# A change to a kernel

A Trainium2 kernel in raw Bass. Each change is traced through the code before it is run; then its result is given, and at the end why.

## The inputs

The reference program's inputs, by name, type and shape:

~~~text
x: float32 [32, 32, 128]
ctx_1024: float32 [32, 257, 128]
L0_xattn_wq: float32 [128, 128]
L0_xattn_bq: float32 [128]
L0_xattn_wk: float32 [128, 128]
L0_xattn_bk: float32 [128]
L0_xattn_wv: float32 [128, 128]
L0_xattn_bv: float32 [128]
L0_xattn_wo: float32 [128, 128]
L0_xattn_bo: float32 [128]
L0_attn_WA: float32 [128, 128]
L0_attn_WB: float32 [128, 128]
L0_attn_WAf: float32 [128, 128]
L0_attn_WBf: float32 [128, 128]
L0_attn_w1: float32 [1, 128]
L0_attn_w2: float32 [1, 128]
L0_attn_b: float32 [1]
L0_attn_Wc: float32 [1, 128]
L0_ffn_gate_kernel: float32 [128, 8]
L0_ffn_w0: float32 [8, 128, 512]
L0_ffn_w1: float32 [8, 128, 512]
L0_ffn_wo: float32 [8, 512, 128]
~~~

## The kernel

This version passes the check below. Parts that the changes do not touch are left out, as marked.

~~~python
from contextlib import ExitStack
import concourse.bass as bass
from concourse import mybir
F32 = mybir.dt.float32
F32R = mybir.dt.float32r
BF16 = mybir.dt.bfloat16
I32 = mybir.dt.int32
U32 = mybir.dt.uint32
ALU = mybir.AluOpType
ACT = mybir.ActivationFunctionType
AX = mybir.AxisListType
B, SQ, D = 32, 32, 128
SKV = 257
KEYS = 256
H, HD = 16, 8
G, J = 4, 4
TOK = B * SQ
NT = TOK // 128
BPT = 128 // SQ
E, F, FC = 8, 512, 4
HALF = TOK // 2
HT = NT // 2
TOPK = 2
SLOT_TILES = (TOPK * TOK + E * 127) // 128
SLOT_BUFS = 6
Y_BUFS = 4
LATE = 2
STORED = SLOT_TILES - LATE
TABLE_ROWS = TOPK * TOK
ROW = D + 2
EPS = 1e-5
Q_SCALE = float(HD) ** -0.5
W_Q, W_K, W_V, W_O, W_B, W_BF = (slice(n * D, (n + 1) * D) for n in range(6))
V_BQ, V_BK, V_BV, V_W1, V_W2, V_B = (slice(n, n + 1) for n in range(6))
KV_BUFS, CTX_BUFS = 4, 3
HEAD_GROUPS = ((0, 1), (1, 4), (4, 6), (6, 8))
LATE_TILES = (4, 8)
def build(nc, x, ctx_keys, ctx_last, weights, vectors, rows, gate, w01, wo, out):
    with ExitStack() as stack:
        def sb(name, shape, dt=F32):
            return stack.enter_context(nc.sbuf_tensor(name, shape, dt))
        def sem(name):
            return stack.enter_context(nc.semaphore(name))
# ... lines 44 to 51 left out
        ident = sb("ident", [128, 128])
# ... lines 53 to 96 left out
        before = sb("before", [128, 128], BF16)
        ones = sb("ones", [128, 128], BF16)
        expert_before = sb("expert_before", [128, E, E])
        tile_starts = sb("tile_starts", [128, E])
        tile_no = sb("tile_no", [128, SLOT_TILES])
        square = sb("square", [128, E, E])
        n_tiles = sb("n_tiles", [128, E])
        first_tile = sb("first_tile", [128, E])
        end_tile = sb("end_tile", [128, E])
        slot = sb("slot", [128, NT, E])
        slot_of = sb("slot_of", [128, TOPK, NT])
        slot_at = sb("slot_at", [128, TOPK, NT], U32)
# ... lines 109 to 113 left out
        row_in_tile = sb("row_in_tile", [128, 2, TOPK * NT, SLOT_TILES], BF16)
        at_slot = sb("at_slot", [128, TOPK * NT, 128], BF16)
        slot_row = sb("slot_row", [128, SLOT_TILES], U32)
        tile_after = sb("tile_after", [1, SLOT_TILES, E])
        tile_expert_f = sb("tile_expert_f", [1, SLOT_TILES])
        tile_expert = sb("tile_expert", [1, SLOT_TILES], I32)
        rows_tok = sb("rows_tok", [128, NT, TOPK, ROW])
        empty_row = sb("empty_row", [128, ROW])
        w01_sb = sb("w01_sb", [128, E, 2, F])
        wo_sb = sb("wo_sb", [128, E, FC, D])
        table_loader = sb("table_loader", [128, 1])
        slot_sb = [sb(f"slot_sb{n}", [128, ROW]) for n in range(SLOT_BUFS)]
        slot_meta = sb("slot_meta", [128, SLOT_TILES, 2])
        slot_ft = [sb(f"slot_ft{n}", [128, 128]) for n in range(2)]
        silu_sb = [sb(f"silu_sb{n}", [128, F]) for n in range(2)]
        w01_now = [sb(f"w01_now{n}", [128, 2, F]) for n in range(2)]
        hid_ft = [sb(f"hid_ft{n}", [128, FC, 128]) for n in range(2)]
        y_sb = [sb(f"y_sb{n}", [128, D]) for n in range(Y_BUFS)]
        y_row = [sb(f"y_row{n}", [128, 1], U32) for n in range(Y_BUFS)]
# ... lines 133 to 138 left out
        planes = nc.dram_tensor("planes", (TOPK * TOK, D), F32).ap()
        table = nc.dram_tensor("table", (TABLE_ROWS + 1, ROW), F32).ap()
        bank = [stack.enter_context(nc.psum_tensor(f"bank{n}", [128, 512], F32)) for n in range(8)]
# ... lines 142 to 149 left out
        expert_in, table_stored = sem("expert_in"), sem("table_stored")
# ... lines 151 to 162 left out
        slot_turned, slot_ft_ready, gate_half_done, up_half_done, silu_ready, hid_ready = (
            sem(n) for n in ("slot_turned", "slot_ft_ready", "gate_half_done", "up_half_done",
                             "silu_ready", "hid_ready"))
        meta_kept = sem("meta_kept")
        token_no_ready, zero_ready, planes_cleared, late_at_ready, late_spread = (
            sem(n) for n in ("token_no_ready", "zero_ready", "planes_cleared", "late_at_ready", "late_spread"))
        gate_w_ready, up_w_ready, y_done, y_ready = (
            sem(n) for n in ("gate_w_ready", "up_w_ready", "y_done", "y_ready"))
        pool_step, dve_step = sem("pool_step"), sem("dve_step")
        consts_ready, xbo_ready, blocks_ready = (
            sem(n) for n in ("consts_ready", "xbo_ready", "blocks_ready"))
# ... lines 174 to 185 left out
                             "gamma_ready", "u_x1_ready"))
        logits_done, top_ready, top_w_ready, chosen_ready, ranks_done = (
            sem(n) for n in ("logits_done", "top_ready", "top_w_ready", "chosen_ready", "ranks_done"))
        empty_ready, twin_ready, tile_expert_ready, x2_ready = (
            sem(n) for n in ("empty_ready", "twin_ready", "tile_expert_ready", "x2_ready"))
        in_tile_ready, row_in_tile_ready, at_slot_ready, slot_row_done, slot_row_ready = (
            sem(n) for n in ("in_tile_ready", "row_in_tile_ready", "at_slot_ready", "slot_row_done", "slot_row_ready"))
        block = stack.enter_context(nc.Block())
        def tile(t):
            return slice(t * 128, (t + 1) * 128)
        def half(n):
            return slice(n * HALF, (n + 1) * HALF)
        def half_tiles(n):
            return slice(n * HT, (n + 1) * HT)
        def half_batches(n):
            return slice(n * B // 2, (n + 1) * B // 2)
        def mixed(n, t):
            return bank[(6, 4)[n] + t // 2][:, (D + 1) * (t % 2):(D + 1) * (t % 2 + 1)]
        def y_stores(s):
            return 16 * (s // Y_BUFS + 1)
        def late_step(b):
            i = LATE_TILES[0] + (b - 1) // 2
            if b < 1 or i >= LATE_TILES[1]:
                return None, None
            return ("turn", "queries")[(b - 1) % 2], i
        def slot_loads(s):
            return 16 * (s // SLOT_BUFS + 1)
        @block.sync
        def _(sp):
            sp.dma_start(x_tok[:, 0, :], x[tile(0), :]).then_inc(x_in[0], 16)
            sp.dma_start(vec_sb[:], vectors).then_inc(vec_in, 16)
            sp.dma_start(x_tok[:, 1:NT, :], x[128:TOK, :].rearrange("(t p) d -> p t d", p=128)).then_inc(x_in[1], 16)
            sp.dma_start(ctx_sb[0][:, 1:BPT, :], ctx_keys[:, 1:BPT, :]).then_inc(ctx_in[0], 16)
            for i in range(1, CTX_BUFS):
                sp.dma_start(ctx_sb[i][:], ctx_keys[:, BPT * i:BPT * (i + 1), :]).then_inc(ctx_in[i], 16)
            sp.dma_start(row_sb[:], rows.partition_broadcast(128)).then_inc(row_in, 16)
            sp.dma_start(gate_sb[:], gate).then_inc(gate_in, 16)
            sp.wait_ge(empty_ready, 1)
            sp.dma_start(table[TABLE_ROWS:TABLE_ROWS + 1, :], empty_row[0:1, :]).then_inc(table_stored, 16)
            sp.wait_ge(zero_ready, 1)
            sp.dma_start(w01_sb[:, 0, :, :], w01[0]).then_inc(expert_in, 16)
            sp.dma_start(wo_sb[:, 0, :, :], wo[0]).then_inc(expert_in, 16)
            for i in range(1, B // BPT):
                if i >= CTX_BUFS:
                    sp.wait_ge(kv_done, BPT * (i - CTX_BUFS + 1))
                    sp.dma_start(ctx_sb[i % CTX_BUFS][:], ctx_keys[:, BPT * i:BPT * (i + 1), :]
                                 ).then_inc(ctx_in[i % CTX_BUFS], 16)
                sp.dma_start(w01_sb[:, i, :, :], w01[i]).then_inc(expert_in, 16)
                sp.dma_start(wo_sb[:, i, :, :], wo[i]).then_inc(expert_in, 16)
            for c in range(TOPK):
                sp.dma_start(planes[TOK * c:TOK * (c + 1), :].rearrange("(p t) d -> p t d", t=NT),
                             zero_rows[:].unsqueeze(1).to_broadcast([128, NT, D])).then_inc(planes_cleared, 16)
            for c in range(TOPK):
                if c == 1:
                    sp.wait_ge(twin_ready, 2)
                sp.wait_ge(top_w_ready, c + 1)
                sp.dma_start(table[TOK * c:TOK * (c + 1), :].rearrange("(t p) r -> p t r", p=128),
                             rows_tok[:, :, c, :]).then_inc(table_stored, 16)
            for s in range(STORED - Y_BUFS, STORED):
                sp.wait_ge(y_stored[s % Y_BUFS], y_stores(s))
            for n in range(2):
                for c in range(TOPK):
                    sp.dma_start(planes_sb[c][:, half_tiles(n), :],
                                 planes[TOK * c:TOK * (c + 1), :].rearrange("(p t) d -> p t d", t=NT)[:, half_tiles(n), :]
                                 ).then_inc(plane_in[TOPK * n + c], 16)
            for n in range(2):
                sp.wait_ge(sum_ready, n + 1)
                sp.dma_start(out[half(n), :].rearrange("(t p) d -> p t d", p=128), out_sb[:, half_tiles(n), :]
                             ).then_inc(out_done, 16)
            sp.wait_ge(out_done, 16 * 2)
        @block.gpsimd
        def _(pool):
            steps = [0]
            def own(ins):
                steps[0] += 1
                ins.then_inc(pool_step, 1)
                pool.wait_ge(pool_step, steps[0])
# ... lines 263 to 271 left out
            def head_inverse_roots(n):
                pool.wait_ge(head_var, n + 1)
                t = slice(*HEAD_GROUPS[n])
                if n >= 2:
                    own(pool.tensor_tensor(rstd[:, t], var_eps[:, t], minus_half[:, t], ALU.pow))
                else:
                    own(pool.tensor_tensor(rstd[:, t], var_eps[:, t], minus_half[:, t], ALU.pow))
                    pool.tensor_tensor(shift[:, t], minus_mean[:, t], rstd[:, t], ALU.mult).then_inc(head_shift, 1)
            def late_normalise(i):
                pool.tensor_scalar(norm_tok[:, i, :], x_tok[:, i, :], mean_var[:, i, 0:1], rstd[:, i:i + 1],
                                   ALU.subtract, ALU.mult).then_inc(late_normed, 1)
            own(pool.memset(minus_half[:], -0.5))
            own(pool.memset(ident[:], 0.0))
            pool.affine_select(out=ident[:], in_=ident[:], compare_op=ALU.not_equal, fill=1.0, base=0,
                               pattern=[[-1, 128]], channel_multiplier=1).then_inc(consts_ready, 1)
            own(pool.memset(head_block[:], 1.0))
            own(pool.affine_select(out=head_block[:], in_=head_block[:], compare_op=ALU.is_ge, fill=0.0,
                                   base=0, pattern=[[-HD, H]], channel_multiplier=1))
            pool.affine_select(out=head_block[:], in_=head_block[:], compare_op=ALU.is_ge, fill=0.0,
                               base=HD - 1, pattern=[[HD, H]], channel_multiplier=-1).then_inc(blocks_ready, 1)
            head_inverse_roots(0)
            head_inverse_roots(1)
            def expert_constants():
# ... lines 295 to 297 left out
                pool.affine_select(out=head_rows[:], in_=head_rows[:], compare_op=ALU.is_ge, fill=0.0,
                                   base=SQ - 1, pattern=[[SQ, J], [0, HD]], channel_multiplier=-1).then_inc(blocks_ready, 1)
                pool.iota(expert_no[:], [[1, E]], base=0, channel_multiplier=0,
                          allow_small_or_imprecise_dtypes=True).then_inc(consts_ready, 1)
                pool.memset(zero_rows[:], 0.0).then_inc(zero_ready, 1)
                own(pool.memset(empty_row[:], 0.0))
                pool.memset(empty_row[:, D + 1:ROW], float(TOPK * TOK)).then_inc(empty_ready, 1)
                pool.iota(rows_tok[:, :, :, D + 1], [[1, NT], [TOK, TOPK]], base=0, channel_multiplier=NT,
                          allow_small_or_imprecise_dtypes=True).then_inc(consts_ready, 1)
                pool.iota(token_no[:], [[1, NT], [NT, 128]], base=0, channel_multiplier=0,
                          allow_small_or_imprecise_dtypes=True).then_inc(token_no_ready, 1)
                pool.iota(tile_starts[:], [[128, E]], base=0, channel_multiplier=0,
                          allow_small_or_imprecise_dtypes=True).then_inc(consts_ready, 1)
                pool.iota(tile_no[:], [[1, SLOT_TILES]], base=0, channel_multiplier=0,
                          allow_small_or_imprecise_dtypes=True).then_inc(consts_ready, 1)
                pool.iota(row_back[:, 0, :, :], [[-TOK, TOPK], [-128, NT]], base=TABLE_ROWS - 128, channel_multiplier=0,
                          allow_small_or_imprecise_dtypes=True)
                pool.iota(row_back[:, 1, :, :], [[0, TOPK], [0, NT]], base=128, channel_multiplier=-1,
                          allow_small_or_imprecise_dtypes=True).then_inc(consts_ready, 1)
                pool.iota(slot_nos[:], [[1, 128]], base=0, channel_multiplier=0,
                          allow_small_or_imprecise_dtypes=True).then_inc(consts_ready, 1)
                pool.memset(ones[:], 1.0).then_inc(consts_ready, 1)
                own(pool.memset(before[:], 1.0))
                own(pool.memset(expert_before[:], 1.0))
                pool.affine_select(out=before[:], in_=before[:], compare_op=ALU.is_gt, fill=0.0, base=0,
                                   pattern=[[1, 128]], channel_multiplier=-1).then_inc(consts_ready, 1)
                pool.affine_select(out=expert_before[:], in_=expert_before[:], compare_op=ALU.is_gt, fill=0.0,
                                   base=0, pattern=[[1, E], [-1, E]], channel_multiplier=0).then_inc(consts_ready, 1)
            def gate_columns(m):
                pool.wait_ge(vec_in, 16)
                if m < 2:
                    pool.tensor_copy(turn_gate[m][:, 0:D], ident[:])
                    pool.tensor_copy(turn_gate[m][:, D:D + 1], vec_sb[:, (V_W1, V_W2)[m]]).then_inc(turn_gate_ready, 1)
                else:
                    pool.memset(turn_gate[2][:, D:D + 1], 0.0)
                    pool.tensor_scalar(turn_gate[2][:, 0:D], ident[:], -1.0, None, ALU.mult).then_inc(turn_gate_ready, 1)
            def residual(i):
                pool.wait_ge(row_in, 16)
                pool.wait_ge(x_in[min(i, 1)], 16)
                pool.tensor_tensor(x1_tok[:, i, :], x_tok[:, i, :], row_sb[:, 0, :], ALU.add).then_inc(xbo_ready, 1)
            def last_key(b):
                if b >= KV_BUFS:
                    pool.wait_ge(scores_done, G * (b - KV_BUFS + 1))
                pool.tensor_copy(kv_sb[b % KV_BUFS][:, 0, KEYS:SKV], k_last[:, b:b + 1]).then_inc(k_last_ready, 1)
# ... lines 342 to 353 left out
            def keep_last(b):
                pool.wait_ge(probs_ready, G * (b + 1))
                pool.tensor_copy(sum_last[:, 1, b, :], p_sb[b % 2][:, :, KEYS]).then_inc(last_kept, 1)
            def add_heads(b):
                pool.wait_ge(o_masked_ready, b + 1)
                m, h = o_masked[b % 2], o_half[b % 2]
                pool.tensor_tensor(h[:], m[:, 0:2, :], m[:, 2:4, :], ALU.add).then_inc(o_half_ready, 1)
                pool.wait_ge(o_half_ready, b + 1)
                pool.tensor_tensor(o_ft[:, SQ * b:SQ * (b + 1)], h[:, 0, :], h[:, 1, :], ALU.add).then_inc(o_added, 1)
            def spread_scales(i):
                pool.wait_ge(scales_ready, i + 1)
                if i >= 1:
                    pool.wait_ge(spread_done, i)
                shape = [128, 2 * BPT * G, SQ]
                pool.tensor_tensor(scale_rows[:].rearrange("p s k g q -> p (s k g) q"),
                                   scales[:].rearrange("p s n -> p (s n)").unsqueeze(2).to_broadcast(shape),
                                   query_ident[:].unsqueeze(1).to_broadcast(shape), ALU.mult).then_inc(scale_rows_ready, 1)
# ... lines 371 to 409 left out
            def gather(s):
                pool.indirect_dma_start(slot_sb[s % SLOT_BUFS][:], None, table,
                                        bass.IndirectOffsetOnAxis(slot_row[:, s:s + 1], 0)
                                        ).then_inc(slot_in[s % SLOT_BUFS], 16)
# ... lines 414 to 441 left out
        def _(act):
            def normalise(nth, src, dst):
                act.wait_ge(shift_ready, nth)
                for t in range(HT):
                    last = act.activation(dst[:, t, :], src[:, t, :], ACT.Identity, scale=rstd[:, t:t + 1],
                                          bias=shift[:, t:t + 1])
                last.then_inc(normed[0], 1)
            def features(nth, src_bank):
                act.wait_ge(norm_turned, 2 * nth - 1)
                act.activation(norm_ft[:, half(0)], src_bank[:], ACT.Copy).then_inc(norm_ft_ready[0], 1)
# ... lines 452 to 456 left out
            def head_normalise(n):
                act.wait_ge(head_shift, n + 1)
                for t in range(*HEAD_GROUPS[n]):
                    last = act.activation(norm_tok[:, t, :], x_tok[:, t, :], ACT.Identity, scale=rstd[:, t:t + 1],
                                          bias=shift[:, t:t + 1])
                last.then_inc(head_normed[n], 1)
            def head_features(n, src):
                act.wait_ge(head_turned, n + 1)
                t = slice(128 * HEAD_GROUPS[n][0], 128 * HEAD_GROUPS[n][1])
                act.activation(norm_ft[:, t], src, ACT.Copy).then_inc(head_ft_ready, 1)
# ... lines 467 to 472 left out
            def softmax(b):
                if b >= 2:
                    act.wait_ge(pt_done, 2 * (b - 1))
                    act.wait_ge(last_kept, b - 1)
                for g in range(G):
                    act.wait_ge(max_ready, G * b + g + 1)
                    act.activation(p_sb[b % 2][:, g, :], s_bank[g][:, 0:SKV], ACT.Exp, bias=neg_max[b % 2][:, g:g + 1],
                                   accum_out=sum_last[:, 0, b, g:g + 1]).then_inc(probs_ready, 1)
            def turned(b):
                for t in range(2):
                    act.wait_ge(pt_done, 2 * b + t + 1)
                    if b >= 2:
                        act.wait_ge(pv_done, b - 1)
                    act.activation(pt_sb[b % 2][:, t, :], pt_bank[t][:], ACT.Copy).then_inc((pt0_ready, pt1_ready)[t], 1)
# ... lines 487 to 496 left out
            for n in range(2):
                act.wait_ge(mix_done, 2 * n + 1)
                act.activation(xf_ft[:, half_batches(n), 1:SQ], bank[n][:].rearrange("p (b q) -> p b q", q=SQ)[:, :, 1:SQ],
                               ACT.Copy).then_inc(xf_ready, 1)
            for n in range(2):
                act.wait_ge(mix_turned, n + 1)
# ... lines 503 to 513 left out
            act.activation(table_loader[:], minus_half[:, 0:1], ACT.Silu)
            def slot_features(s):
                act.wait_ge(slot_turned, s + 1)
                if s >= 2:
                    act.wait_ge(up_half_done, s - 1)
                act.activation(slot_ft[s % 2][:], bank[7][:, 0:128], ACT.Copy).then_inc(slot_ft_ready, 1)
            def gate_weights(s):
                expert = act.value_load(tile_expert[0:1, s:s + 1], min_val=0, max_val=E - 1)
                if s >= 2:
                    act.wait_ge(gate_half_done, s - 1)
                act.activation(w01_now[s % 2][:, 0, :], w01_sb[:, bass.ds(expert, 1), 0, :].rearrange("p e f -> p (e f)"),
                               ACT.Copy).then_inc(gate_w_ready, 1)
            act.wait_ge(expert_in, 32 * E)
            act.wait_ge(tile_expert_ready, 1)
            gate_weights(0)
            slot_features(0)
            for s in range(SLOT_TILES):
                if s + 1 < SLOT_TILES:
                    slot_features(s + 1)
                act.wait_ge(gate_half_done, s + 1)
                if s >= 2:
                    act.wait_ge(hid_ready, s - 1)
                act.activation(silu_sb[s % 2][:], bank[s % 2][:], ACT.Silu).then_inc(silu_ready, 1)
                if s + 1 < SLOT_TILES:
                    gate_weights(s + 1)
        @block.tensor
        def _(pe):
            def keep_clock_up(products, free_bank):
                for _ in range(products):
                    pe.matmul(free_bank[:], ident[:], w_sb[:, 0:512], start=True, stop=True)
            def turn(nth, n, src, dst):
                pe.wait_ge(normed[n], nth)
                for t in range(HT):
                    last = pe.transpose(dst[:, tile(t)], src[:, HT * n + t, :], ident[:])
                last.then_inc(norm_turned, 1)
            def keep_warm(products):
                for _ in range(products):
                    pe.matmul(bank[3][:, 0:128], ident[:], ident[:], start=True, stop=True)
            def head_turn(n, dst):
                pe.wait_ge(head_normed[n], 1)
                first = HEAD_GROUPS[n][0]
                for t in range(*HEAD_GROUPS[n]):
                    last = pe.transpose(dst[:, tile(t - first)], norm_tok[:, t, :], ident[:])
                last.then_inc(head_turned, 1)
            def head_queries(n, dst):
                pe.wait_ge(head_ft_ready, n + 1)
                t = slice(128 * HEAD_GROUPS[n][0], 128 * HEAD_GROUPS[n][1])
                pe.matmul(dst, w_sb[:, W_Q], norm_ft[:, t], start=True, stop=True).then_inc(head_q_done, 1)
            def keys_values(b):
                if b >= 1:
# ... lines 564 to 588 left out
            def turn_probs(b):
                pe.wait_ge(probs_ready, G * (b + 1))
                for t in range(2):
                    if b >= 1:
                        pe.wait_ge((pt0_ready, pt1_ready)[t], b)
                    for g in range(G):
                        last = pe.transpose(pt_bank[t][:, tile(g)], p_sb[b % 2][:, g, tile(t)], ident[:])
                    last.then_inc(pt_done, 1)
            def spread(i):
                pe.wait_ge(scale_rows_ready, i + 1)
                for g in range(G):
                    last = pe.matmul(o_bank[SQ * g:SQ * (g + 1), 128:128 + 2 * 128], head_rows[:].rearrange("p j d -> p (j d)"),
                                     scale_rows[:, :, :, g, :], start=True, stop=True)
                last.then_inc(spread_done, 1)
# ... lines 603 to 651 left out
            def output_product(n):
                pe.wait_ge(att_ready, HT * (n + 1))
                for t in range(HT):
                    last = pe.matmul(bank[2 + n][:, tile(t)], att_ft[:, tile(HT * n + t)], w_sb[:, W_O],
                                     start=True, stop=True)
                last.then_inc(wo_done, 1)
# ... lines 658 to 715 left out
            def turn_slots(s):
                pe.wait_ge(slot_in[s % SLOT_BUFS], slot_loads(s))
                if s >= 1:
                    pe.wait_ge(slot_ft_ready, s)
                pe.transpose(bank[7][:, 0:128], slot_sb[s % SLOT_BUFS][:, 0:D], ident[:]).then_inc(slot_turned, 1)
            def half_hidden(s, m):
                if m == 0:
                    pe.wait_ge(slot_ft_ready, s + 1)
                pe.wait_ge((gate_w_ready, up_w_ready)[m], s + 1)
                if s >= 2:
                    pe.wait_ge((silu_ready, hid_ready)[m], s - 1)
                for c in range(FC):
                    last = pe.matmul(bank[2 * m + s % 2][:, tile(c)], w01_now[s % 2][:, m, tile(c)], slot_ft[s % 2][:],
                                     start=True, stop=True)
                last.then_inc((gate_half_done, up_half_done)[m], 1)
            def project(s):
                pe.wait_ge(hid_ready, s + 1)
                if s >= 1:
                    pe.wait_ge(y_ready, s)
                for c in range(FC):
                    last = pe.matmul(bank[5][:, 0:D], hid_ft[s % 2][:, c, :],
                                     wo_sb[:, bass.ds(expert[s], 1), c, :].rearrange("p e d -> p (e d)"),
                                     start=(c == 0), stop=(c == FC - 1))
                last.then_inc(y_done, 1)
            def spread_late(s):
                pe.wait_ge(late_at_ready, s - STORED + 1)
                pe.wait_ge(y_ready, s + 1)
                for n in range(2):
                    for t in range(HT):
                        last = pe.matmul(bank[(4, 6)[n]][:, tile(t)], late_at[s - STORED][:, HT * n + t, :],
                                         y_sb[s % Y_BUFS][:], start=False, stop=(s == SLOT_TILES - 1), skip_group_check=True)
                    last.then_inc(late_spread, 1)
            pe.wait_ge(tile_expert_ready, 1)
            pe.wait_ge(expert_in, 32 * E)
            expert = {}
            def load_expert(s):
                expert[s] = pe.value_load(tile_expert[0:1, s:s + 1], min_val=0, max_val=E - 1)
            load_expert(0)
            turn_slots(0)
            for s in range(SLOT_TILES):
                half_hidden(s, 0)
                if s + 1 < SLOT_TILES:
                    load_expert(s + 1)
                if s + 1 < SLOT_TILES:
                    turn_slots(s + 1)
                half_hidden(s, 1)
                if s >= 1:
                    project(s - 1)
                if s > STORED:
                    spread_late(s - 1)
            project(SLOT_TILES - 1)
            spread_late(SLOT_TILES - 1)
        @block.vector
        def _(dve):
            steps = [0]
            def own(ins):
                steps[0] += 1
                ins.then_inc(dve_step, 1)
                dve.wait_ge(dve_step, steps[0])
# ... lines 775 to 785 left out
            def normalise(nth, src, dst):
                dve.wait_ge(rstd_ready, nth)
                for t in range(HT, NT):
                    last = dve.tensor_scalar(dst[:, t, :], src[:, t, :], mean_var[:, t, 0:1],
                                             rstd[:, t:t + 1], ALU.subtract, ALU.mult)
                last.then_inc(normed[1], 1)
            def features(nth, src_bank):
                dve.wait_ge(norm_turned, 2 * nth)
                dve.tensor_copy(norm_ft[:, half(1)], src_bank[:]).then_inc(norm_ft_ready[1], 1)
# ... lines 795 to 817 left out
            def head_query_rows():
                dve.wait_ge(head_q_done, 2)
                dve.tensor_scalar(q_ft[:, 128:512], o_bank[:, 0:384], vec_sb[:, V_BQ], Q_SCALE, ALU.add, ALU.mult
                                  ).then_inc(head_q_ready, 1)
# ... lines 822 to 844 left out
            def keys_values(b):
                dve.wait_ge(kv_done, b + 1)
                if b >= KV_BUFS:
                    dve.wait_ge(pv_done, b - KV_BUFS + 1)
                dve.tensor_tensor(kv_sb[b % KV_BUFS][:, :, 0:KEYS], kv_bank[:].rearrange("p (s k) -> p s k", s=2), kv_bias[:],
                                  ALU.add).then_inc(kv_ready, 1)
# ... lines 851 to 873 left out
            def scale_last(i):
                dve.wait_ge(spread_done, i + 1)
                dve.wait_ge(kl_ready, 1)
                shape = [128, BPT, SQ]
                dve.tensor_tensor(last_part[:].rearrange("p (k q) -> p k q", q=SQ),
                                  o_bank[:, 256:384].rearrange("p (k q) -> p k q", q=SQ),
                                  v_last[:, BPT * i:BPT * (i + 1)].unsqueeze(2).to_broadcast(shape), ALU.mult)
            def scale_keys(i):
                dve.wait_ge(o_added, BPT * (i + 1))
                dve.tensor_tensor(keys_part[:], o_bank[:, 128:256], o_ft[:, tile(i)], ALU.mult).then_inc(spread_read, 1)
            def finish_tile(i):
                dve.wait_ge(spread_read, i + 1)
                dve.scalar_tensor_tensor(out=att_ft[:, tile(i)], in0=last_part[:], scalar=vec_sb[:, V_BV],
                                         in1=keys_part[:], op0=ALU.add, op1=ALU.add).then_inc(att_ready, 1)
# ... lines 888 to 921 left out
            for n in range(2):
# ... lines 923 to 928 left out
                last.then_inc(x2_ready, 1)
                dve.wait_ge(x2_ready, n + 1)
                statistics(n, x2_tok)
            normalise(2, x2_tok, rows_tok[:, :, 0, 0:D])
# ... lines 933 to 949 left out
            own(last)
            dve.tensor_tensor(chosen[:], pick[:, 0, :, :], pick[:, 1, :, :], ALU.add).then_inc(chosen_ready, 1)
            ee = [128, E, E]
            dve.wait_ge(ranks_done, 1)
            own(dve.tensor_tensor(square[:], bank[7][:, 128:128 + E].unsqueeze(2).to_broadcast(ee),
                                  tile_starts[:].unsqueeze(1).to_broadcast(ee), ALU.is_gt))
            own(dve.tensor_reduce(n_tiles[:], square[:], AX.X, ALU.add))
            own(dve.tensor_tensor(square[:], n_tiles[:].unsqueeze(1).to_broadcast(ee), expert_before[:], ALU.mult))
            own(dve.tensor_reduce(first_tile[:], square[:], AX.X, ALU.add))
            dve.wait_ge(ranks_done, 2)
            own(dve.scalar_tensor_tensor(out=slot[:], in0=first_tile[:].unsqueeze(1).to_broadcast(te),
                                         scalar=128.0, in1=bank[6][:, 0:NT * E].rearrange("p (t e) -> p t e", e=E),
                                         op0=ALU.mult, op1=ALU.add))
            for c in range(TOPK):
                last = dve.tensor_tensor(pick[:, c, :, :], pick[:, c, :, :], slot[:], ALU.mult)
# ... lines 965 to 970 left out
            dve.tensor_tensor(in_tile[:], slot_tile[:].unsqueeze(3).to_broadcast(ne),
                              tile_no[:].unsqueeze(1).unsqueeze(1).to_broadcast(ne), ALU.is_equal).then_inc(in_tile_ready, 1)
            for c in range(TOPK):
                shape = [128, NT, 128]
                dve.tensor_tensor(at_slot[:, NT * c:NT * (c + 1), :], slot_in_tile[:, c, :].unsqueeze(2).to_broadcast(shape),
                                  slot_nos[:].unsqueeze(1).to_broadcast(shape), ALU.is_equal).then_inc(at_slot_ready, 1)
            dve.wait_ge(slot_row_done, 1)
            dve.tensor_scalar(slot_row[:], bank[5][:, 0:SLOT_TILES], -1.0, float(TABLE_ROWS), ALU.mult, ALU.add
                              ).then_inc(slot_row_ready, 1)
            se = [1, SLOT_TILES, E]
            own(dve.tensor_tensor(end_tile[:], first_tile[:], n_tiles[:], ALU.add))
            own(dve.tensor_tensor(tile_after[:], tile_no[0:1, 0:SLOT_TILES].unsqueeze(2).to_broadcast(se),
                                  end_tile[0:1, :].unsqueeze(1).to_broadcast(se), ALU.is_ge))
            own(dve.tensor_reduce(tile_expert_f[:], tile_after[:], AX.X, ALU.add))
            dve.tensor_scalar(tile_expert[:], tile_expert_f[:], float(E - 1), None, ALU.min
                              ).then_inc(tile_expert_ready, 1)
            def keep_meta(s):
                dve.wait_ge(slot_in[s % SLOT_BUFS], slot_loads(s))
                dve.tensor_copy(slot_meta[:, s, :], slot_sb[s % SLOT_BUFS][:, D:ROW]).then_inc(meta_kept, 1)
            def up_weights(s):
                expert = dve.value_load(tile_expert[0:1, s:s + 1], min_val=0, max_val=E - 1)
                if s >= 2:
                    dve.wait_ge(up_half_done, s - 1)
                dve.tensor_copy(w01_now[s % 2][:, 1, :], w01_sb[:, bass.ds(expert, 1), 1, :].rearrange("p e f -> p (e f)")
                                ).then_inc(up_w_ready, 1)
            def place_late(s):
                n = s - STORED
                dve.wait_ge(meta_kept, s + 1)
                own(dve.tensor_scalar(late_token[n][:], slot_meta[:, s, 1:2], float(TOK), -float(TOK), ALU.is_ge, ALU.mult))
                own(dve.tensor_tensor(late_token[n][:], late_token[n][:], slot_meta[:, s, 1:2], ALU.add))
                dve.wait_ge(token_no_ready, 1)
                dve.tensor_scalar(late_at[n][:], token_no[:], late_token[n][:], None, ALU.is_equal).then_inc(late_at_ready, 1)
            def weigh_output(s):
                dve.wait_ge(y_done, s + 1)
                dve.wait_ge(meta_kept, s + 1)
                if s >= Y_BUFS:
                    dve.wait_ge(y_stored[s % Y_BUFS], y_stores(s - Y_BUFS))
                if s < STORED:
                    dve.tensor_copy(y_row[s % Y_BUFS][:], slot_meta[:, s, 1:2])
                dve.tensor_scalar(y_sb[s % Y_BUFS][:], bank[5][:, 0:D], slot_meta[:, s, 0:1], None,
                                  ALU.mult).then_inc(y_ready, 1)
            dve.wait_ge(expert_in, 32 * E)
            dve.wait_ge(tile_expert_ready, 1)
            up_weights(0)
            keep_meta(0)
            for s in range(SLOT_TILES):
                if s + 1 < SLOT_TILES:
                    keep_meta(s + 1)
                    up_weights(s + 1)
                dve.wait_ge(silu_ready, s + 1)
                dve.wait_ge(up_half_done, s + 1)
                if s >= 2:
                    dve.wait_ge(y_done, s - 1)
                dve.tensor_tensor(hid_ft[s % 2][:].rearrange("p c r -> p (c r)"), silu_sb[s % 2][:], bank[2 + s % 2][:],
                                  ALU.mult).then_inc(hid_ready, 1)
                if s >= 1:
                    weigh_output(s - 1)
                if STORED <= s + 1 < SLOT_TILES:
                    place_late(s + 1)
            weigh_output(SLOT_TILES - 1)
            for n in range(2):
                dve.wait_ge(late_spread, 2 * (LATE - 1) + n + 1)
                dve.wait_ge(planes_added, n + 1)
# ... lines 1034 to 1036 left out
def kernel(**inputs):
# ... lines 1038 to 1057 left out
    args = [nc.dram_tensor(name, v.shape, mybir.dt.from_np(v.dtype), kind="ExternalInput").ap()
            for name, v in arrays.items()]
    out = nc.dram_tensor("out", (TOK, D), F32, kind="ExternalOutput").ap()
# ... lines 1061 to 1064 left out
~~~

## The check

Each version is built for the chip and then run in the instruction-level simulator with its race detector on. The run must end, and the outputs must be finite and agree with the reference within bounds. A version can fail by a data race, a semaphore race, a deadlock, NaN or inf, wrong values, a read of memory that it has not written, or a refusal by the build. The simulator fills memory that was never written with NaN and refuses most reads of bytes that still belong to an earlier tile. The race detector takes semaphore waits and drains, with what follows from them, as order. Queue order serves between TensorE's matmuls and transposes, except in the row-tile case below; on another engine it does not order a compute instruction's write after an earlier compute instruction's read, whatever the distance. It also counts as data races, when nothing orders them, two engines on one PSUM bank and 32-partition quadrant, reads included; two matmuls from different row tiles of one tiling mode into one bank and quadrant; and two Pool instructions in which different Q7 cores both read or both write the same 16 partitions, the cores being counted from each operand's start partition. A wait on an engine's compute instruction covers its earlier compute instructions. Most reads of SBUF or PSUM bytes last written under another tensor's name are refused, padding included.

## Change 1, to the kernel above

~~~diff
--- before.py
+++ after.py
@@ -21,9 +21,14 @@
 HALF = TOK // 2
 HT = NT // 2
 TOPK = 2
-SLOT_TILES = (TOPK * TOK + E * 127) // 128
+SUB = 128
+PARTS = 128 // SUB
+SUBS = (TOPK * TOK + E * (SUB - 1)) // SUB
+MOST = TOK // SUB
+SLOT_TILES = -(-SUBS // PARTS)
 SLOT_BUFS = 6
 Y_BUFS = 4
+FT_BUFS = 3
 LATE = 2
 STORED = SLOT_TILES - LATE
 TABLE_ROWS = TOPK * TOK
@@ -97,12 +102,14 @@
         before = sb("before", [128, 128], BF16)
         ones = sb("ones", [128, 128], BF16)
         expert_before = sb("expert_before", [128, E, E])
-        tile_starts = sb("tile_starts", [128, E])
+        sub_starts = sb("sub_starts", [128, MOST])
         tile_no = sb("tile_no", [128, SLOT_TILES])
+        sub_no = sb("sub_no", [128, SLOT_TILES * PARTS])
+        over = sb("over", [128, E, MOST])
         square = sb("square", [128, E, E])
-        n_tiles = sb("n_tiles", [128, E])
-        first_tile = sb("first_tile", [128, E])
-        end_tile = sb("end_tile", [128, E])
+        n_subs = sb("n_subs", [128, E])
+        first_sub = sb("first_sub", [128, E])
+        end_sub = sb("end_sub", [128, E])
         slot = sb("slot", [128, NT, E])
         slot_of = sb("slot_of", [128, TOPK, NT])
         slot_at = sb("slot_at", [128, TOPK, NT], U32)
@@ -114,9 +121,9 @@
         row_in_tile = sb("row_in_tile", [128, 2, TOPK * NT, SLOT_TILES], BF16)
         at_slot = sb("at_slot", [128, TOPK * NT, 128], BF16)
         slot_row = sb("slot_row", [128, SLOT_TILES], U32)
-        tile_after = sb("tile_after", [1, SLOT_TILES, E])
-        tile_expert_f = sb("tile_expert_f", [1, SLOT_TILES])
-        tile_expert = sb("tile_expert", [1, SLOT_TILES], I32)
+        sub_after = sb("sub_after", [1, SLOT_TILES * PARTS, E])
+        sub_expert_f = sb("sub_expert_f", [1, SLOT_TILES * PARTS])
+        sub_expert = sb("sub_expert", [1, SLOT_TILES * PARTS], I32)
         rows_tok = sb("rows_tok", [128, NT, TOPK, ROW])
         empty_row = sb("empty_row", [128, ROW])
         w01_sb = sb("w01_sb", [128, E, 2, F])
@@ -124,9 +131,9 @@
         table_loader = sb("table_loader", [128, 1])
         slot_sb = [sb(f"slot_sb{n}", [128, ROW]) for n in range(SLOT_BUFS)]
         slot_meta = sb("slot_meta", [128, SLOT_TILES, 2])
-        slot_ft = [sb(f"slot_ft{n}", [128, 128]) for n in range(2)]
+        slot_ft = [sb(f"slot_ft{n}", [128, 128]) for n in range(FT_BUFS)]
         silu_sb = [sb(f"silu_sb{n}", [128, F]) for n in range(2)]
-        w01_now = [sb(f"w01_now{n}", [128, 2, F]) for n in range(2)]
+        hid_sb = [sb(f"hid_sb{n}", [128, FC, 128]) for n in range(2)]
         hid_ft = [sb(f"hid_ft{n}", [128, FC, 128]) for n in range(2)]
         y_sb = [sb(f"y_sb{n}", [128, D]) for n in range(Y_BUFS)]
         y_row = [sb(f"y_row{n}", [128, 1], U32) for n in range(Y_BUFS)]
@@ -163,11 +170,11 @@
         slot_turned, slot_ft_ready, gate_half_done, up_half_done, silu_ready, hid_ready = (
             sem(n) for n in ("slot_turned", "slot_ft_ready", "gate_half_done", "up_half_done",
                              "silu_ready", "hid_ready"))
+        hid_turned, hid_ft_ready = sem("hid_turned"), sem("hid_ft_ready")
         meta_kept = sem("meta_kept")
         token_no_ready, zero_ready, planes_cleared, late_at_ready, late_spread = (
             sem(n) for n in ("token_no_ready", "zero_ready", "planes_cleared", "late_at_ready", "late_spread"))
-        gate_w_ready, up_w_ready, y_done, y_ready = (
-            sem(n) for n in ("gate_w_ready", "up_w_ready", "y_done", "y_ready"))
+        y_done, y_ready = sem("y_done"), sem("y_ready")
         pool_step, dve_step = sem("pool_step"), sem("dve_step")
         consts_ready, xbo_ready, blocks_ready = (
             sem(n) for n in ("consts_ready", "xbo_ready", "blocks_ready"))
@@ -186,8 +193,8 @@
                              "gamma_ready", "u_x1_ready"))
         logits_done, top_ready, top_w_ready, chosen_ready, ranks_done = (
             sem(n) for n in ("logits_done", "top_ready", "top_w_ready", "chosen_ready", "ranks_done"))
-        empty_ready, twin_ready, tile_expert_ready, x2_ready = (
-            sem(n) for n in ("empty_ready", "twin_ready", "tile_expert_ready", "x2_ready"))
+        empty_ready, twin_ready, sub_expert_ready, x2_ready = (
+            sem(n) for n in ("empty_ready", "twin_ready", "sub_expert_ready", "x2_ready"))
         in_tile_ready, row_in_tile_ready, at_slot_ready, slot_row_done, slot_row_ready = (
             sem(n) for n in ("in_tile_ready", "row_in_tile_ready", "at_slot_ready", "slot_row_done", "slot_row_ready"))
         block = stack.enter_context(nc.Block())
@@ -306,8 +313,10 @@
                           allow_small_or_imprecise_dtypes=True).then_inc(consts_ready, 1)
                 pool.iota(token_no[:], [[1, NT], [NT, 128]], base=0, channel_multiplier=0,
                           allow_small_or_imprecise_dtypes=True).then_inc(token_no_ready, 1)
-                pool.iota(tile_starts[:], [[128, E]], base=0, channel_multiplier=0,
+                pool.iota(sub_starts[:], [[SUB, MOST]], base=0, channel_multiplier=0,
                           allow_small_or_imprecise_dtypes=True).then_inc(consts_ready, 1)
+                pool.iota(sub_no[:], [[1, SLOT_TILES * PARTS]], base=0, channel_multiplier=0,
+                          allow_small_or_imprecise_dtypes=True)
                 pool.iota(tile_no[:], [[1, SLOT_TILES]], base=0, channel_multiplier=0,
                           allow_small_or_imprecise_dtypes=True).then_inc(consts_ready, 1)
                 pool.iota(row_back[:, 0, :, :], [[-TOK, TOPK], [-128, NT]], base=TABLE_ROWS - 128, channel_multiplier=0,
@@ -514,28 +523,26 @@
             act.activation(table_loader[:], minus_half[:, 0:1], ACT.Silu)
             def slot_features(s):
                 act.wait_ge(slot_turned, s + 1)
+                if s >= FT_BUFS:
+                    act.wait_ge(up_half_done, s - FT_BUFS + 1)
+                act.activation(slot_ft[s % FT_BUFS][:], bank[7][:, 0:128], ACT.Copy).then_inc(slot_ft_ready, 1)
+            def hidden_features(s):
+                act.wait_ge(hid_turned, s + 1)
                 if s >= 2:
-                    act.wait_ge(up_half_done, s - 1)
-                act.activation(slot_ft[s % 2][:], bank[7][:, 0:128], ACT.Copy).then_inc(slot_ft_ready, 1)
-            def gate_weights(s):
-                expert = act.value_load(tile_expert[0:1, s:s + 1], min_val=0, max_val=E - 1)
-                if s >= 2:
-                    act.wait_ge(gate_half_done, s - 1)
-                act.activation(w01_now[s % 2][:, 0, :], w01_sb[:, bass.ds(expert, 1), 0, :].rearrange("p e f -> p (e f)"),
-                               ACT.Copy).then_inc(gate_w_ready, 1)
-            act.wait_ge(expert_in, 32 * E)
-            act.wait_ge(tile_expert_ready, 1)
-            gate_weights(0)
+                    act.wait_ge(y_done, s - 1)
+                act.activation(hid_ft[s % 2][:].rearrange("p c r -> p (c r)"), bank[5][:], ACT.Copy).then_inc(hid_ft_ready, 1)
             slot_features(0)
-            for s in range(SLOT_TILES):
-                if s + 1 < SLOT_TILES:
-                    slot_features(s + 1)
-                act.wait_ge(gate_half_done, s + 1)
-                if s >= 2:
-                    act.wait_ge(hid_ready, s - 1)
-                act.activation(silu_sb[s % 2][:], bank[s % 2][:], ACT.Silu).then_inc(silu_ready, 1)
-                if s + 1 < SLOT_TILES:
-                    gate_weights(s + 1)
+            slot_features(1)
+            for s in range(SLOT_TILES + 1):
+                if s < SLOT_TILES:
+                    act.wait_ge(gate_half_done, s + 1)
+                    if s >= 2:
+                        act.wait_ge(hid_ready, s - 1)
+                    act.activation(silu_sb[s % 2][:], bank[s % 2][:], ACT.Silu).then_inc(silu_ready, 1)
+                if s >= 1:
+                    hidden_features(s - 1)
+                if s + 2 < SLOT_TILES:
+                    slot_features(s + 2)
         @block.tensor
         def _(pe):
             def keep_clock_up(products, free_bank):
@@ -721,21 +728,31 @@
             def half_hidden(s, m):
                 if m == 0:
                     pe.wait_ge(slot_ft_ready, s + 1)
-                pe.wait_ge((gate_w_ready, up_w_ready)[m], s + 1)
                 if s >= 2:
                     pe.wait_ge((silu_ready, hid_ready)[m], s - 1)
-                for c in range(FC):
-                    last = pe.matmul(bank[2 * m + s % 2][:, tile(c)], w01_now[s % 2][:, m, tile(c)], slot_ft[s % 2][:],
+                for c in range(PARTS):
+                    rows = slice(SUB * c, SUB * (c + 1))
+                    last = pe.matmul(bank[2 * m + s % 2][rows, :], slot_ft[s % FT_BUFS][:, rows],
+                                     w01_sb[:, bass.ds(expert[s][c], 1), m, :].rearrange("p e f -> p (e f)"),
                                      start=True, stop=True)
                 last.then_inc((gate_half_done, up_half_done)[m], 1)
+            def turn_hidden(s):
+                pe.wait_ge(hid_ready, s + 1)
+                if s >= 1:
+                    pe.wait_ge(hid_ft_ready, s)
+                for c in range(FC):
+                    last = pe.transpose(bank[5][:, tile(c)], hid_sb[s % 2][:, c, :], ident[:])
+                last.then_inc(hid_turned, 1)
             def project(s):
-                pe.wait_ge(hid_ready, s + 1)
+                pe.wait_ge(hid_ft_ready, s + 1)
                 if s >= 1:
                     pe.wait_ge(y_ready, s)
                 for c in range(FC):
-                    last = pe.matmul(bank[5][:, 0:D], hid_ft[s % 2][:, c, :],
-                                     wo_sb[:, bass.ds(expert[s], 1), c, :].rearrange("p e d -> p (e d)"),
-                                     start=(c == 0), stop=(c == FC - 1))
+                    for n in range(PARTS):
+                        rows = slice(SUB * n, SUB * (n + 1))
+                        last = pe.matmul(bank[7][rows, 128:128 + D], hid_ft[s % 2][:, c, rows],
+                                         wo_sb[:, bass.ds(expert[s][n], 1), c, :].rearrange("p e d -> p (e d)"),
+                                         start=(c == 0), stop=(c == FC - 1))
                 last.then_inc(y_done, 1)
             def spread_late(s):
                 pe.wait_ge(late_at_ready, s - STORED + 1)
@@ -745,25 +762,30 @@
                         last = pe.matmul(bank[(4, 6)[n]][:, tile(t)], late_at[s - STORED][:, HT * n + t, :],
                                          y_sb[s % Y_BUFS][:], start=False, stop=(s == SLOT_TILES - 1), skip_group_check=True)
                     last.then_inc(late_spread, 1)
-            pe.wait_ge(tile_expert_ready, 1)
+            pe.wait_ge(sub_expert_ready, 1)
             pe.wait_ge(expert_in, 32 * E)
             expert = {}
-            def load_expert(s):
-                expert[s] = pe.value_load(tile_expert[0:1, s:s + 1], min_val=0, max_val=E - 1)
-            load_expert(0)
+            def load_experts(s):
+                _, expert[s] = nc.values_load_multi_w_load_instructions(
+                    sub_expert[0:1, PARTS * s:PARTS * (s + 1)], engines=[mybir.EngineType.PE], min_val=0, max_val=E - 1)
             turn_slots(0)
-            for s in range(SLOT_TILES):
-                half_hidden(s, 0)
+            turn_slots(1)
+            load_experts(0)
+            for s in range(SLOT_TILES + 2):
+                if s < SLOT_TILES:
+                    half_hidden(s, 0)
+                    half_hidden(s, 1)
                 if s + 1 < SLOT_TILES:
-                    load_expert(s + 1)
-                if s + 1 < SLOT_TILES:
-                    turn_slots(s + 1)
-                half_hidden(s, 1)
-                if s >= 1:
-                    project(s - 1)
-                if s > STORED:
-                    spread_late(s - 1)
-            project(SLOT_TILES - 1)
+                    load_experts(s + 1)
+                if s == SLOT_TILES + 1:
+                    for n in range(STORED, SLOT_TILES - 1):
+                        spread_late(n)
+                if s >= 2:
+                    project(s - 2)
+                if 1 <= s <= SLOT_TILES:
+                    turn_hidden(s - 1)
+                if s + 2 < SLOT_TILES:
+                    turn_slots(s + 2)
             spread_late(SLOT_TILES - 1)
         @block.vector
         def _(dve):
@@ -951,14 +973,15 @@
             dve.tensor_tensor(chosen[:], pick[:, 0, :, :], pick[:, 1, :, :], ALU.add).then_inc(chosen_ready, 1)
             ee = [128, E, E]
             dve.wait_ge(ranks_done, 1)
-            own(dve.tensor_tensor(square[:], bank[7][:, 128:128 + E].unsqueeze(2).to_broadcast(ee),
-                                  tile_starts[:].unsqueeze(1).to_broadcast(ee), ALU.is_gt))
-            own(dve.tensor_reduce(n_tiles[:], square[:], AX.X, ALU.add))
-            own(dve.tensor_tensor(square[:], n_tiles[:].unsqueeze(1).to_broadcast(ee), expert_before[:], ALU.mult))
-            own(dve.tensor_reduce(first_tile[:], square[:], AX.X, ALU.add))
+            em = [128, E, MOST]
+            own(dve.tensor_tensor(over[:], bank[7][:, 128:128 + E].unsqueeze(2).to_broadcast(em),
+                                  sub_starts[:].unsqueeze(1).to_broadcast(em), ALU.is_gt))
+            own(dve.tensor_reduce(n_subs[:], over[:], AX.X, ALU.add))
+            own(dve.tensor_tensor(square[:], n_subs[:].unsqueeze(1).to_broadcast(ee), expert_before[:], ALU.mult))
+            own(dve.tensor_reduce(first_sub[:], square[:], AX.X, ALU.add))
             dve.wait_ge(ranks_done, 2)
-            own(dve.scalar_tensor_tensor(out=slot[:], in0=first_tile[:].unsqueeze(1).to_broadcast(te),
-                                         scalar=128.0, in1=bank[6][:, 0:NT * E].rearrange("p (t e) -> p t e", e=E),
+            own(dve.scalar_tensor_tensor(out=slot[:], in0=first_sub[:].unsqueeze(1).to_broadcast(te),
+                                         scalar=float(SUB), in1=bank[6][:, 0:NT * E].rearrange("p (t e) -> p t e", e=E),
                                          op0=ALU.mult, op1=ALU.add))
             for c in range(TOPK):
                 last = dve.tensor_tensor(pick[:, c, :, :], pick[:, c, :, :], slot[:], ALU.mult)
@@ -977,22 +1000,16 @@
             dve.wait_ge(slot_row_done, 1)
             dve.tensor_scalar(slot_row[:], bank[5][:, 0:SLOT_TILES], -1.0, float(TABLE_ROWS), ALU.mult, ALU.add
                               ).then_inc(slot_row_ready, 1)
-            se = [1, SLOT_TILES, E]
-            own(dve.tensor_tensor(end_tile[:], first_tile[:], n_tiles[:], ALU.add))
-            own(dve.tensor_tensor(tile_after[:], tile_no[0:1, 0:SLOT_TILES].unsqueeze(2).to_broadcast(se),
-                                  end_tile[0:1, :].unsqueeze(1).to_broadcast(se), ALU.is_ge))
-            own(dve.tensor_reduce(tile_expert_f[:], tile_after[:], AX.X, ALU.add))
-            dve.tensor_scalar(tile_expert[:], tile_expert_f[:], float(E - 1), None, ALU.min
-                              ).then_inc(tile_expert_ready, 1)
+            se = [1, SLOT_TILES * PARTS, E]
+            own(dve.tensor_tensor(end_sub[:], first_sub[:], n_subs[:], ALU.add))
+            own(dve.tensor_tensor(sub_after[:], sub_no[0:1, :].unsqueeze(2).to_broadcast(se),
+                                  end_sub[0:1, :].unsqueeze(1).to_broadcast(se), ALU.is_ge))
+            own(dve.tensor_reduce(sub_expert_f[:], sub_after[:], AX.X, ALU.add))
+            dve.tensor_scalar(sub_expert[:], sub_expert_f[:], float(E - 1), None, ALU.min
+                              ).then_inc(sub_expert_ready, 1)
             def keep_meta(s):
                 dve.wait_ge(slot_in[s % SLOT_BUFS], slot_loads(s))
                 dve.tensor_copy(slot_meta[:, s, :], slot_sb[s % SLOT_BUFS][:, D:ROW]).then_inc(meta_kept, 1)
-            def up_weights(s):
-                expert = dve.value_load(tile_expert[0:1, s:s + 1], min_val=0, max_val=E - 1)
-                if s >= 2:
-                    dve.wait_ge(up_half_done, s - 1)
-                dve.tensor_copy(w01_now[s % 2][:, 1, :], w01_sb[:, bass.ds(expert, 1), 1, :].rearrange("p e f -> p (e f)")
-                                ).then_inc(up_w_ready, 1)
             def place_late(s):
                 n = s - STORED
                 dve.wait_ge(meta_kept, s + 1)
@@ -1007,27 +1024,24 @@
                     dve.wait_ge(y_stored[s % Y_BUFS], y_stores(s - Y_BUFS))
                 if s < STORED:
                     dve.tensor_copy(y_row[s % Y_BUFS][:], slot_meta[:, s, 1:2])
-                dve.tensor_scalar(y_sb[s % Y_BUFS][:], bank[5][:, 0:D], slot_meta[:, s, 0:1], None,
+                dve.tensor_scalar(y_sb[s % Y_BUFS][:], bank[7][:, 128:128 + D], slot_meta[:, s, 0:1], None,
                                   ALU.mult).then_inc(y_ready, 1)
-            dve.wait_ge(expert_in, 32 * E)
-            dve.wait_ge(tile_expert_ready, 1)
-            up_weights(0)
             keep_meta(0)
-            for s in range(SLOT_TILES):
-                if s + 1 < SLOT_TILES:
-                    keep_meta(s + 1)
-                    up_weights(s + 1)
-                dve.wait_ge(silu_ready, s + 1)
-                dve.wait_ge(up_half_done, s + 1)
+            keep_meta(1)
+            for s in range(SLOT_TILES + 2):
+                if s < SLOT_TILES:
+                    dve.wait_ge(silu_ready, s + 1)
+                    dve.wait_ge(up_half_done, s + 1)
+                    if s >= 2:
+                        dve.wait_ge(hid_turned, s - 1)
+                    dve.tensor_tensor(hid_sb[s % 2][:].rearrange("p c r -> p (c r)"), silu_sb[s % 2][:], bank[2 + s % 2][:],
+                                      ALU.mult).then_inc(hid_ready, 1)
                 if s >= 2:
-                    dve.wait_ge(y_done, s - 1)
-                dve.tensor_tensor(hid_ft[s % 2][:].rearrange("p c r -> p (c r)"), silu_sb[s % 2][:], bank[2 + s % 2][:],
-                                  ALU.mult).then_inc(hid_ready, 1)
-                if s >= 1:
-                    weigh_output(s - 1)
-                if STORED <= s + 1 < SLOT_TILES:
-                    place_late(s + 1)
-            weigh_output(SLOT_TILES - 1)
+                    weigh_output(s - 2)
+                if s + 2 < SLOT_TILES:
+                    keep_meta(s + 2)
+                if STORED <= s < SLOT_TILES:
+                    place_late(s)
             for n in range(2):
                 dve.wait_ge(late_spread, 2 * (LATE - 1) + n + 1)
                 dve.wait_ge(planes_added, n + 1)
~~~

### Trace

1. The diff, hunk by hunk.
- Constants: SUB=128, PARTS=1, SUBS=(2048+1016)//128=23, MOST=8, SLOT_TILES=23, STORED=21, FT_BUFS=3.
- Buffers: `sub_starts` [128,8], `n_subs`, `first_sub`, `end_sub` replace `tile_starts`, `n_tiles`, `first_tile`, `end_tile`; `sub_no` [128,23] and `over` [128,8,8] are new.
- `sub_after`, `sub_expert_f`, `sub_expert` replace their tile_* forms.
- `slot_ft` grows to 3, `w01_now` goes, `hid_sb` (2) comes.
- Semaphores: `hid_turned`, `hid_ft_ready` added; `gate_w_ready`, `up_w_ready` removed; `sub_expert_ready` renamed.
- Pool: iota of `sub_starts`, new iota of `sub_no` with no increment.
- ACT: `slot_features` uses s%3; new `hidden_features` reads `bank[5]`; `gate_weights` and its waits go; new loop.
- PE: `half_hidden` swaps operands; new `turn_hidden` writes `bank[5]`; `project` writes `bank[7][rows, 128:128 + D]`; new expert load and loop.
- DVE: rank arithmetic renamed; `up_weights` goes; `weigh_output` reads `bank[7][:, 128:128 + D]`; new loop writes `hid_sb`.

2. Constants and space. The old SLOT_TILES was 3064//128=23, equal to the new one. SBUF loses 2×4096 bytes per partition (`w01_now`), gains 2×2048 (`hid_sb`), 512 (`slot_ft`) and a few hundred more, so it shrinks. The semaphore count is unchanged.

3. `sub_no` has no increment. Is the DVE read ordered? The next Pool instruction, the iota of `tile_no`, carries `.then_inc(consts_ready, 1)`, and the check lets a wait on a compute instruction cover earlier compute instructions of that engine. DVE reads `tile_no` for `in_tile` before `sub_after`. The DVE wait on `consts_ready` is in lines left out. The two iotas write different tensors.

4. Rank arithmetic. `over` compares counts with 0,128,…,896; a count is at most 1024, so 8 thresholds suffice. `over`, `n_subs`, `first_sub`, `end_sub` and `sub_after` are each written through `own(...)` before their read. Values equal the old ones.

5. Operand legality. `half_hidden`: stationary `slot_ft[s % 3][:, 0:128]` (feature × slot), moving `w01_sb[:, ds(expert), m, :]` with 512 columns, output `bank[2m + s%2][0:128, :]`, 512 fp32, one bank. The result is slot × hidden. `turn_hidden` transposes four 128-column blocks into `bank[5]`, giving hidden × slot, which ACT copies to `hid_ft`; `project` contracts over hidden. The shapes agree. The register-indexed moving operand has the form `project` uses on `wo_sb`. What `nc.values_load_multi_w_load_instructions` accepts is not printed, and the Trainium skill does not say.

6. Removed waits. ACT and DVE lose `expert_in` and `tile_expert_ready`. Neither reads `w01_sb` or the expert table any more; PE keeps `pe.wait_ge(sub_expert_ready, 1)` and `pe.wait_ge(expert_in, 32 * E)`. DVE's read of `bank[5]` for `slot_row` precedes `sub_expert_ready` on DVE, so the first `turn_hidden` write follows it.

7. Issue orders.
- PE: turn_slots(0), turn_slots(1); s=0: hh(0), turn_slots(2); s=1: hh(1), turn_hidden(0), turn_slots(3); s=2: hh(2), project(0), turn_hidden(1), turn_slots(4); s=3: hh(3), project(1), turn_hidden(2), turn_slots(5).
- ACT: sf(0), sf(1); s=0: silu0, sf(2); s=1: silu1, hf(0), sf(3); s=2: silu2, hf(1), sf(4).
- DVE: keep_meta(0), (1); s=0: hid0, keep_meta(2); s=1: hid1, keep_meta(3); s=2: hid2, weigh(0), keep_meta(4).

8. SBUF reuse. sf(3) rewrites `slot_ft[0]` after `up_half_done >= 1`, the last read of slot 0. hid2 rewrites `hid_sb[0]` after `hid_turned >= 1`. hf(2) rewrites `hid_ft[0]` after `y_done >= 1`. turn_hidden(1) rewrites `bank[5]` after `hid_ft_ready >= 1`. Each is held by a printed wait.

9. Bank 7 now holds the slot transposes in columns 0:128 and the projection in 128:256, both on all 128 partitions. The Trainium skill, page "PSUM — Partial Sum Buffer", states that two engines on one bank and quadrant collide even at disjoint columns, reads against reads included. Each pair needs an order.

10. project(0), a PE write, against sf(3), an ACT read of `bank[7][:, 0:128]`. sf(3) starts after `slot_turned >= 4`, from turn_slots(3) in PE trip 1. Does project(0) follow sf(3)? Its waits and those before it: `pe.wait_ge(hid_ft_ready, s + 1)` = 1 is hf(0), issued before sf(3). hh(2,0) waits `slot_ft_ready >= 3`, which is sf(2), and `silu_ready >= 1`; hh(2,1) waits `hid_ready >= 1`, hid0, which follows silu0 only. turn_slots(3) waited `slot_ft_ready >= 3` too. None reaches sf(3). In the other direction sf(3) waits `slot_turned >= 4` and `up_half_done >= 1`, both from PE instructions before project(0). The first wait for `slot_ft_ready >= 4` comes in turn_slots(4), after project(0). The pair is unordered on bank 7.

11. weigh(0), a DVE read of `bank[7][:, 128:256]`, against turn_slots(4), a PE write of `bank[7][:, 0:128]`. weigh(0) waits `y_done >= 1`. PE then runs turn_hidden(1) (`hid_ready >= 2`, hid1; `hid_ft_ready >= 1`) and turn_slots(4) (`slot_in`, `slot_ft_ready >= 4`). `y_ready >= 1` is first waited in project(1), a trip later. The gather into slot 4 is a first load of that buffer; its Pool waits are left out, and keep_meta(4) waits only for the load. Nothing printed orders the read before the write. weigh(0) against sf(4) is a further read-read pair with no order: sf(4) waits `slot_turned >= 5` and `up_half_done >= 2`.

12. Middle trip, s=12. project(10) waits `hid_ft_ready >= 11`, hf(10) in ACT trip 11, while sf(13) follows it in that trip; hh(12,0) needs only `slot_ft_ready >= 13`, sf(12). The gap of step 10 recurs until sf(22).

13. Accumulation. The four matmuls of `project` are consecutive on PE with `start=(c == 0)`; no transpose sits inside the group, so the sum is intact. The clearing of bank bits leaves the data in columns 0:128.

14. Deadlock test at the ends. hh(2,0) needs sf(2), which needs turn_slots(2), issued in trip 0: met. PE trip 24: spread_late(21) waits `y_ready >= 22`, weigh(21) in DVE trip 23, needing project(21) of PE trip 23: met, and `late_at_ready >= 1` from DVE trip 21. project(22) waits hf(22), ACT trip 23, after turn_hidden(22): met. spread_late(22) waits weigh(22): met. keep_meta(s+2) comes a trip earlier; the Pool's waits for gather and scatter are left out. No cycle appears in printed lines.

15. Weighing. Values, shapes and first writes hold. The missing order on bank 7 does not depend on the schedule, since no wait chain joins sf(3) to project(0), nor weigh(0) to turn_slots(4); it arises in the third trip of the expert loop. A build refusal of the new load helper, or a hang in the unseen Pool loop, is only possible and is unsupported by printed lines. The forecast is a data race, a PSUM conflict on `bank[7]` between PE and ACT, with PE against DVE close behind.

Verdict before the run: it fails with a data race (chance of passing: 4 in 100).

### Result

The version failed with a data race.

~~~text
PsumBankConflict: PSUM bank conflict (core 0): PE WRITE(bank7) and the earlier Activation READ(bank7) both use PSUM bank 7, partitions 0-31, and nothing orders them: the earlier instruction is Activation instruction #230 and engine PE is only synchronized with Activation instructions through #229.
Prior Instruction I-1246 : ACT Activation wait:S[up_half_done]>=1 out=[dt.float32@slot_ft0_set:[[128, 128], [1, 128]]] in=[dt.float32@bank7_set:[[512, 128], [1, 128]], 0, 1, 0] func=ActivationFunctionType.Copy  update:S[slot_ft_ready]++1
Current Instruction I-2988 :  PE Matmult out=[dt.float32@bank7_set+128:[[512, 128], [1, 128]]] in=[dt.float32@wo_sb_set:R[PE_tmp_2986][[4096, 128], [1, 128]], dt.float32@hid_ft0_set:[[512, 128], [1, 128]]] start_tensor_calc=True stop_tensor_calc=False tile_size=(128, 128) tile_position=(0, 0) 
~~~

## Trying a fix

Step 10 found it: I-2988 is the first matmul of `project(0)` on `hid_ft0`, and I-1246, with `up_half_done` >= 1, is sf(3), Activation #230, while PE is synchronized through #229. Step 11's reads by `weigh_output` need order too: PE waits on `slot_ft_ready` and `y_ready` close both.

~~~diff
--- before.py
+++ after.py
@@ -723,4 +723,6 @@
             def turn_slots(s):
                 pe.wait_ge(slot_in[s % SLOT_BUFS], slot_loads(s))
+                if s >= 4:
+                    pe.wait_ge(y_ready, s - 3)
                 if s >= 1:
                     pe.wait_ge(slot_ft_ready, s)
@@ -746,4 +748,5 @@
             def project(s):
                 pe.wait_ge(hid_ft_ready, s + 1)
+                pe.wait_ge(slot_ft_ready, min(s + 4, SLOT_TILES))
                 if s >= 1:
                     pe.wait_ge(y_ready, s)
~~~

`project(s)` now follows sf(s+3), and `weigh_output(s)` follows it through `y_done`. `turn_slots(s)` follows `weigh_output(s-4)`, so sf(s) does too. Both counts come from work whose PE inputs were issued earlier, and the cap at 23 serves the tail. No storage is added. The remaining risk is a deadlock through the Pool's left-out gather and scatter order, or a second fault in hidden lines; six slot buffers make the deadlock unlikely. Chance of passing: 86 in 100.

The patched version passed the check.

The run confirms that the two waits together remove every bank 7 conflict the check can see and bring no deadlock; neither wait was run alone, and the patched version was not run on a chip. It cures the fault with the change kept whole. It gives up the overlaps that conflicted: `project(s)` with `slot_features(s + 3)`, `turn_slots(s + 4)` with `weigh_output(s)`, and `weigh_output(s)` with `slot_features(s + 4)`. The forecast's view that a deadlock was unlikely rested partly on left-out Pool lines.

## Why change 1 failed

The deciding rule is in the Trainium skill, page "PSUM — Partial Sum Buffer": two engines on one bank and quadrant collide even at disjoint columns.

The same ACT read stands in the original kernel. There `project` wrote `bank[5]`, and the loop's only writer of bank 7 was `turn_slots`, held by `pe.wait_ge(slot_ft_ready, s)`.

The fault would also show on a chip whenever the two accesses overlap: that page reports a `PSUM_COLLISION` error and mostly wrong data for the reader (not run on a chip).

The trace in hindsight. Steps 9 and 10 hold and decided the case. The second conflict of step 11 was not reached by the first run, and the patch orders it as well, so no run shows it alone. Steps 3 and 14 lean on left-out lines, as step 11 does in part. The doubt of step 5 is settled: the build accepted `nc.values_load_multi_w_load_instructions`. The doubt about a hang is settled for the simulator, since the patched version keeps the same loops and ends.

To carry over. When a change moves a matmul output into free columns of a PSUM bank that another engine already reads or writes, trace an order between every two accesses by different engines to that bank and quadrant, trip by trip. A wait on one instruction does not cover the next instruction of that engine.
